# A change to a kernel

A Trainium2 kernel in raw Bass. Each change is traced through the code before it is run; then its result is given, and at the end why.

## The inputs

From the reference program:

~~~python
kernel_name = 'mk_adaln_ffn_d1_seqx_r8_d6c93b'
~~~

The reference program's inputs, by name, type and shape:

~~~text
x: float32 [8, 128, 128]
itok_B_0_8: int32 [8]
L0_cond_W1: float32 [10, 128, 32]
L0_cond_b1: float32 [10, 32]
L0_cond_W2: float32 [10, 32, 128]
L0_cond_b2: float32 [10, 128]
L0_cond_gamma: float32 [10, 128]
L0_cond_beta: float32 [10, 128]
L0_ffn_router_w: float32 [8, 128]
L0_ffn_expert_gate: float32 [8, 128, 256]
L0_ffn_expert_up: float32 [8, 128, 256]
L0_ffn_expert_down: float32 [8, 256, 128]
L0_ffn_shared_gate: float32 [128, 256]
L0_ffn_shared_up: float32 [128, 256]
L0_ffn_shared_down: float32 [256, 128]
~~~

## The kernel

This version passes the check below. Lines that stand in the diff are not repeated here, as marked.

~~~python
from contextlib import ExitStack
import concourse.bass as bass
from concourse import mybir
from concourse.alu_op_type import AluOpType as ALU
P = 128
F32 = mybir.dt.float32
BF16 = mybir.dt.bfloat16
I32 = mybir.dt.int32
U32 = mybir.dt.uint32
ACT = mybir.ActivationFunctionType
AX_X = mybir.AxisListType.X
LN_EPS = 1e-5
def adaln_moe_kernel(nc, x, ids, w1, b1, w2, b2, gamma, beta, router_w,
                     expert_gate, expert_up, expert_down, shared_gate, shared_up, shared_down, out):
    B, S, H = x.shape
    L, _, A = w1.shape
    E, _, FF = expert_gate.shape
    K2 = FF // P
    T = B * S
    assert S == P and H == P and K2 == 2
    GROUPS = 2
    GB = B // GROUPS
    OVER = (T - P) // P
    TILES = E + OVER
    ROW = H + 1
    NO_TOKEN = 4 * T
    slots_x = nc.dram_tensor("slots_x", (TILES * P, ROW), F32, kind="Internal").ap()
    slots_r = nc.dram_tensor("slots_r", (TILES * P, H), F32, kind="Internal").ap()
    out_rows = out.rearrange("b s h -> (b s) h")
    with ExitStack() as ctx:
        def sb(name, shape, dt=F32):
            return ctx.enter_context(nc.sbuf_tensor(name, shape, dt))
        def sem(name):
            return ctx.enter_context(nc.semaphore(name))
        bank = [ctx.enter_context(nc.psum_tensor(f"bank{i}", [P, 512], F32)) for i in range(8)]
        ident = sb("ident", [P, P])
        tri = sb("tri", [P, P], BF16)
        ones = sb("ones", [P, P], BF16)
        rev = sb("rev", [P, E])
        before = sb("before", [E, E], BF16)
# ... lines 41 to 47 stand in the diff
        ids_sb = sb("ids_sb", [L, B], I32)
        w1_all = sb("w1_all", [P, L, A])
        w2_all = sb("w2_all", [A + 1, L, H])
        b1_rows = sb("b1_rows", [L, A])
        gamma_rows = sb("gamma_rows", [L, H])
        beta_rows = sb("beta_rows", [L, H])
        rw_rows = sb("rw_rows", [E, H])
        gu_sh = sb("gu_sh", [P, 2, FF])
        down_sh = sb("down_sh", [P, K2, H])
        gu_ex = sb("gu_ex", [P, E, 2 * FF])
        down_ex = sb("down_ex", [P, E, K2, H])
        lang_hot = sb("lang_hot", [L, B])
        params = sb("params", [P, 3 * B + E])
# ... lines 61 to 67 stand in the diff
        eps = sb("eps", [P, 1])
        rstd = sb("rstd", [P, B])
        z = sb("z", [P, B, H])
        nT = sb("nT", [P, B, S])
        top = sb("top", [P, B])
        score = sb("score", [P, B])
        is_top = sb("is_top", [P, B, E])
        ranked = sb("ranked", [P, B, E])
        first = sb("first", [P, B])
        hot = sb("hot", [P, B, E], BF16)
        over_k = sb("over_k", [E, OVER])
        over_n = sb("over_n", [E, 1], BF16)
        base = sb("base", [P, B])
        place_hot = sb("place_hot", [P, B, E])
        place = sb("place", [P, B])
        slot_fix = sb("slot_fix", [P, B])
        shift_hot = sb("shift_hot", [P, B, E])
        shift = sb("shift", [P, B])
        shifted = sb("shifted", [P, B])
        slot = sb("slot", [P, B], U32)
        past = sb("past", [1, OVER, E - 1])
        over_ex_f = sb("over_ex_f", [1, OVER])
        over_ex = sb("over_ex", [1, OVER], I32)
        x_rows = sb("x_rows", [P, B, ROW])
        sg = sb("sg", [P, 2, 512])
        hs = sb("hs", [P, K2, T])
        r_rows = sb("r_rows", [P, B, H])
        slot_x = sb("slot_x", [P, TILES, ROW])
# ... lines 96 to 113 stand in the diff
        slot_done, over_ex_done = sem("slot_done"), sem("over_ex_done")
        n_ps, x_rows_done = sem("n_ps"), sem("x_rows_done")
        fill_x, fill_r, x_out, r_out = sem("fill_x"), sem("fill_r"), sem("x_out"), sem("r_out")
        sg_ps, su_ps, sg_done, hs_done = sem("sg_ps"), sem("su_ps"), sem("sg_done"), sem("hs_done")
        sd_ps, r_done = sem("sd_ps"), sem("r_done")
        X_PIECES = [(0, 1), (1, 4), (4, 9), (9, TILES)]
        R_PIECES = [(0, 4), (4, TILES)]
        slot_x_in = [sem(f"slot_x_in{i}") for i in range(len(X_PIECES))]
        slot_r_in = [sem(f"slot_r_in{i}") for i in range(len(R_PIECES))]
        exT_ps, exT_done, gu_ps, eg_done = sem("exT_ps"), sem("exT_done"), sem("gu_ps"), sem("eg_done")
        eh_done, ehT_ps, ehT_done = sem("eh_done"), sem("ehT_ps"), sem("ehT_done")
        y_ps, y_done = sem("y_ps"), sem("y_done")
        y_out = [sem(f"y_out{i}") for i in range(4)]
        def piece_of(pieces, j):
# ... lines 128 to 133 stand in the diff
                regs = [engine.alloc_register(f"{row.name}_{k}") for k in range(i, min(i + 4, n))]
                engine.reg_load(regs, row[0:1, i:i + len(regs)])
                values += [engine.snap(r, min_val=0, max_val=high) for r in regs]
            return values
        block = ctx.enter_context(nc.Block())
        @block.sync
# ... lines 140 to 148 stand in the diff
            sp.dma_start(rw_rows[:], router_w).then_inc(par_in, 16)
            sp.wait_ge(dve_const, 2)
            sp.dma_start(slots_x.rearrange("(j p) w -> p j w", p=P),
                         empty_row[:].unsqueeze(1).to_broadcast([P, TILES, ROW])).then_inc(fill_x, 16)
            sp.dma_start(gu_sh[:, 0, :], shared_gate).then_inc(sh_in, 16)
            sp.dma_start(gu_sh[:, 1, :], shared_up).then_inc(sh_in, 16)
            sp.dma_start(down_sh[:], shared_down.rearrange("(k p) h -> p k h", p=P)).then_inc(sh_in, 16)
            sp.dma_start(slots_r.rearrange("(j p) h -> p j h", p=P),
                         empty_row[:, 0:H].unsqueeze(1).to_broadcast([P, TILES, H])).then_inc(fill_r, 16)
            sp.dma_start(gu_ex[:, :, 0:FF], expert_gate.rearrange("e d f -> d e f")).then_inc(gu_in, 16)
            sp.dma_start(gu_ex[:, :, FF:2 * FF], expert_up.rearrange("e d f -> d e f")).then_inc(gu_in, 16)
            sp.dma_start(down_ex[:], expert_down.rearrange("e (k p) h -> p e k h", p=P)).then_inc(down_in, 16)
            sp.wait_ge(x_out, 16 * B)
            for i, (a, b) in enumerate(X_PIECES):
                sp.dma_start(slot_x[:, a:b, :], slots_x[a * P:b * P, :].rearrange("(j p) w -> p j w", p=P)
                             ).then_inc(slot_x_in[i], 16)
            sp.wait_ge(r_out, 16 * B)
            for i, (a, b) in enumerate(R_PIECES):
                sp.dma_start(slot_r[:, a:b, :], slots_r[a * P:b * P, :].rearrange("(j p) h -> p j h", p=P)
                             ).then_inc(slot_r_in[i], 16)
        @block.gpsimd
        def _(pool):
            nc.gpsimd.memset(ident[:], 0.0).then_inc(pool_const, 1)
            pool.wait_ge(pool_const, 1)
            nc.gpsimd.affine_select(out=ident[:], in_=ident[:], compare_op=ALU.not_equal, fill=1.0, base=0,
                                    pattern=[[-1, P]], channel_multiplier=1).then_inc(pool_const, 1)
            nc.gpsimd.iota(lang_no[:], [[0, 1]], base=0, channel_multiplier=1,
                           allow_small_or_imprecise_dtypes=True).then_inc(pool_const, 1)
# ... lines 177 to 184 stand in the diff
            nc.gpsimd.affine_select(out=tri[:], in_=tri[:], compare_op=ALU.is_gt, fill=0.0, base=0,
                                    pattern=[[1, P]], channel_multiplier=-1).then_inc(pool_const, 1)
            nc.gpsimd.affine_select(out=before[:], in_=before[:], compare_op=ALU.is_gt, fill=0.0, base=0,
                                    pattern=[[1, E]], channel_multiplier=-1).then_inc(pool_const, 1)
            nc.gpsimd.iota(rev[:], [[-1, E]], base=E, channel_multiplier=0,
                           allow_small_or_imprecise_dtypes=True).then_inc(pool_const, 1)
            nc.gpsimd.iota(behind[:], [[-P, E]], base=P * (E - 1), channel_multiplier=0,
                           allow_small_or_imprecise_dtypes=True).then_inc(pool_const, 1)
            nc.gpsimd.iota(thresholds[:], [[P, OVER]], base=P, channel_multiplier=0,
                           allow_small_or_imprecise_dtypes=True).then_inc(pool_const, 1)
            nc.gpsimd.iota(bounds[:], [[P, OVER], [-P, E - 1]], base=P * (E - 2), channel_multiplier=0,
                           allow_small_or_imprecise_dtypes=True).then_inc(pool_const, 1)
            nc.gpsimd.iota(x_rows[:, :, H].bitcast(I32), [[P, B]], base=0, channel_multiplier=1).then_inc(pool_const, 1)
            pool.wait_ge(pool_const, 12)
            pool.wait_ge(fill_x, 16)
            pool.wait_ge(slot_done, 1)
            for b in range(B):
                pool.wait_ge(x_rows_done, b + 1)
                nc.gpsimd.indirect_dma_start(
                    out=slots_x, out_offset=bass.IndirectOffsetOnAxis(ap=slot[:, b:b + 1], axis=0),
                    in_=x_rows[:, b, :], in_offset=None).then_inc(x_out, 16)
            pool.wait_ge(fill_r, 16)
            for b in range(B):
                pool.wait_ge(r_done, b // GB + 1)
                nc.gpsimd.indirect_dma_start(
                    out=slots_r, out_offset=bass.IndirectOffsetOnAxis(ap=slot[:, b:b + 1], axis=0),
                    in_=r_rows[:, b, :], in_offset=None).then_inc(r_out, 16)
            for j in range(TILES):
                pool.wait_ge(slot_x_in[piece_of(X_PIECES, j)], 16)
                pool.wait_ge(y_done, j + 1)
                nc.gpsimd.indirect_dma_start(
                    out=out_rows,
                    out_offset=bass.IndirectOffsetOnAxis(ap=slot_x[:, j, H:H + 1].bitcast(U32), axis=0),
                    in_=y[:, j % 4, :], in_offset=None, bounds_check=T - 1, oob_is_err=False,
                ).then_inc(y_out[j % 4], 16)
            for i in range(4):
                pool.wait_ge(y_out[i], 16 * len(range(i, TILES, 4)))
        @block.tensor
# ... lines 223 to 275 stand in the diff
                last.then_inc(n_ps, 1)
            pe.wait_ge(pool_const, 12)
            pe.wait_ge(dve_const, 3)
            pe.wait_ge(hot_done, 1)
            for b in range(B):
                last = nc.tensor.matmul(bank[7][0:E, 0:1], hot[:, b, :], ones[:, 0:1], start=(b == 0), stop=(b == B - 1))
            last.then_inc(count_ps, 1)
            nc.tensor.matmul(bank[2][:, 0:B * E], tri[:], hot[:], start=True, stop=False, skip_group_check=True)
            for b in range(B - 1):
                last = nc.tensor.matmul(bank[2][:, (b + 1) * E:B * E], ones[:],
                                        hot[:, b:b + 1, :].to_broadcast([P, B - 1 - b, E]),
                                        start=False, stop=(b == B - 2), skip_group_check=True)
            last.then_inc(pos_ps, 1)
            nc.tensor.matmul(bank[5][:, 0:E], ones[0:1, :], behind[:], start=True, stop=False)
            pe.wait_ge(over_n_done, 1)
            nc.tensor.matmul(bank[5][:, 0:E], over_n[:].to_broadcast([E, P]), before[:],
                             start=False, stop=True).then_inc(shift_ps, 1)
            pe.wait_ge(sh_in, 48)
            for s in range(GROUPS):
                for k in range(K2):
                    i = s * K2 + k
                    if i >= 2:
                        pe.wait_ge(hs_done, i - 1)
                    for u in range(2):
                        nc.tensor.matmul(bank[SH_BANKS[k][u]][:], gu_sh[:, u, k * P:(k + 1) * P],
                                         nT[:, s * GB:(s + 1) * GB, :], start=True, stop=True
                                         ).then_inc(su_ps if u else sg_ps, 1)
            for g in range(GROUPS):
                pe.wait_ge(hs_done, K2 * (g + 1))
                pe.wait_ge(x_rows_done, GB * (g + 1))
                for b in range(g * GB, (g + 1) * GB):
                    for k in range(K2):
                        last = nc.tensor.matmul(bank[3 + 3 * g][:, (b % GB) * H:(b % GB + 1) * H],
                                                hs[:, k, b * S:(b + 1) * S], down_sh[:, k, :],
                                                start=(k == 0), stop=(k == K2 - 1))
                last.then_inc(sd_ps, 1)
            def turn_x(j):
                pe.wait_ge(slot_x_in[piece_of(X_PIECES, j)], 16)
# ... lines 314 to 344 stand in the diff
            pe.wait_ge(hs_done, K2 * GROUPS)
            pe.wait_ge(r_done, GROUPS)
            for j in range(TILES + 2):
# ... lines 348 to 364 stand in the diff
                act.wait_ge(xT_ps, g + 1)
# ... lines 366 to 384 stand in the diff
            for b in range(B):
                act.wait_ge(n_ps, b // GB + 1)
                nc.scalar.activation(x_rows[:, b, 0:H], bank[3 + 3 * (b // GB)][:, (b % GB) * H:(b % GB + 1) * H], ACT.Copy,
                                     scale=score[:, b:b + 1]).then_inc(x_rows_done, 1)
            for i in range(GROUPS * K2):
                act.wait_ge(sg_ps, i + 1)
                if i >= 2:
                    act.wait_ge(hs_done, i - 1)
                nc.scalar.activation(sg[:, i % 2, :], bank[SH_BANKS[i % K2][0]][:], ACT.Silu).then_inc(sg_done, 1)
            def x_evacuate(j):
                act.wait_ge(exT_ps, j + 1)
                if j >= 2:
                    act.wait_ge(gu_ps, j - 1)
# ... lines 398 to 409 stand in the diff
            nc.vector.memset(eps[:], LN_EPS).then_inc(warm_set, 1)
            nc.vector.memset(hT[A:A + 1, :, :], 1.0).then_inc(dve_const, 1)
            nc.vector.memset(empty_row[:, 0:H], 0.0)
            nc.vector.memset(empty_row[:, H:ROW].bitcast(I32), NO_TOKEN).then_inc(dve_const, 1)
            nc.vector.memset(ones[:], 1.0).then_inc(dve_const, 1)
# ... lines 415 to 432 stand in the diff
            def normalize(g):
                dve.wait_ge(std_done, g + 1)
# ... lines 435 to 448 stand in the diff
            nc.vector.tensor_reduce(top[:], logits, AX_X, ALU.max).then_inc(top_done, 1)
            dve.wait_ge(top_done, 1)
            nc.vector.tensor_tensor(is_top[:], logits, top[:].unsqueeze(2).to_broadcast([P, B, E]),
                                    ALU.is_equal).then_inc(route, 1)
            dve.wait_ge(route, 1)
            nc.vector.tensor_tensor(ranked[:], is_top[:], rev[:].unsqueeze(1).to_broadcast([P, B, E]),
                                    ALU.mult).then_inc(route, 1)
            dve.wait_ge(route, 2)
            nc.vector.tensor_reduce(first[:], ranked[:], AX_X, ALU.max).then_inc(route, 1)
            dve.wait_ge(route, 3)
            nc.vector.tensor_tensor(hot[:], ranked[:], first[:].unsqueeze(2).to_broadcast([P, B, E]),
                                    ALU.is_equal).then_inc(hot_done, 1)
            nc.vector.tensor_scalar(base[:], first[:], -float(P), float(P * E), ALU.mult, ALU.add).then_inc(route, 1)
            dve.wait_ge(count_ps, 1)
            nc.vector.tensor_scalar(over_k[:], thresholds[:], bank[7][0:E, 0:1], None, ALU.is_lt, ALU.add,
                                    accum_out=over_n[:]).then_inc(over_n_done, 1)
            dve.wait_ge(pos_ps, 1)
            dve.wait_ge(hot_done, 1)
            before_me = bank[2][:, 0:B * E].rearrange("p (b e) -> p b e", b=B)
            nc.vector.tensor_tensor(place_hot[:], before_me, hot[:], ALU.mult).then_inc(pos_read, 1)
            dve.wait_ge(pos_read, 1)
            nc.vector.tensor_reduce(place[:], place_hot[:], AX_X, ALU.add).then_inc(route, 1)
            dve.wait_ge(shift_ps, 1)
            nc.vector.tensor_tensor(shift_hot[:], hot[:], bank[5][:, 0:E].unsqueeze(1).to_broadcast([P, B, E]),
                                    ALU.mult).then_inc(route, 1)
            dve.wait_ge(route, 5)
            nc.vector.tensor_tensor(slot_fix[:], place[:], base[:], ALU.add).then_inc(route, 1)
            dve.wait_ge(route, 6)
            nc.vector.tensor_reduce(shift[:], shift_hot[:], AX_X, ALU.add).then_inc(route, 1)
            dve.wait_ge(route, 8)
            nc.vector.scalar_tensor_tensor(out=shifted[:], in0=place[:], scalar=float(P), in1=shift[:],
                                           op0=ALU.is_ge, op1=ALU.mult).then_inc(route, 1)
            dve.wait_ge(route, 9)
            nc.vector.tensor_tensor(slot[:], slot_fix[:], shifted[:], ALU.add).then_inc(slot_done, 1)
            nc.vector.tensor_tensor(past[:], bank[5][0:1, 1:E].unsqueeze(1).to_broadcast([1, OVER, E - 1]), bounds[:],
                                    ALU.is_le).then_inc(route, 1)
            dve.wait_ge(route, 10)
            nc.vector.tensor_reduce(over_ex_f[:], past[:], AX_X, ALU.add).then_inc(route, 1)
            dve.wait_ge(route, 11)
            nc.vector.tensor_copy(over_ex[:], over_ex_f[:]).then_inc(over_ex_done, 1)
            for i in range(GROUPS * K2):
                s, k = i // K2, i % K2
                dve.wait_ge(sg_done, i + 1)
                dve.wait_ge(su_ps, i + 1)
                nc.vector.tensor_tensor(hs[:, k, s * 512:(s + 1) * 512], sg[:, i % 2, :], bank[SH_BANKS[k][1]][:],
                                        ALU.mult).then_inc(hs_done, 1)
            for g in range(GROUPS):
                dve.wait_ge(sd_ps, g + 1)
                nc.vector.tensor_tensor(r_rows[:, g * GB:(g + 1) * GB, :], bank[3 + 3 * g][:],
# ... lines 498 to 506 stand in the diff
                dve.wait_ge(slot_r_in[piece_of(R_PIECES, j)], 16)
                if j >= 4:
                    dve.wait_ge(y_out[j % 4], 16 * (j // 4))
# ... lines 510 to 525 stand in the diff
        "L0_ffn_shared_gate", "L0_ffn_shared_up", "L0_ffn_shared_down"]
def kernel(**inputs):
    import numpy as _np
    import concourse.bacc as _bacc
    from concourse import mybir as _mybir
    from concourse.bass_utils import run_bass_kernel_spmd as _run
    nc = _bacc.Bacc("TRN2", target_bir_lowering=False, num_devices=1)
    arrays, args = {}, []
    for name in _INS:
        a = _np.ascontiguousarray(inputs[name])
        arrays[f"in_{name}_dram"] = a
        args.append(nc.dram_tensor(f"in_{name}_dram", a.shape, _mybir.dt.from_np(a.dtype), kind="ExternalInput").ap())
    out = nc.dram_tensor("out_dram", inputs["x"].shape, _mybir.dt.float32, kind="ExternalOutput").ap()
    adaln_moe_kernel(nc, *args, out)
    r = _run(nc, [arrays], core_ids=[0])
    return r.results[0]["out_dram"]
~~~

## The check

Each version is built for the chip and then run in the instruction-level simulator with its race detector on. The run must end, and the outputs must be finite and agree with the reference within bounds. A version can fail by a data race, a semaphore race, a deadlock, NaN or inf, wrong values, a read of memory that it has not written, or a refusal by the build. The simulator fills memory that was never written with NaN and refuses most reads of bytes that still belong to an earlier tile.

## Change 1, to the kernel above

~~~diff
--- before.py
+++ after.py
@@ -41,7 +41,7 @@
         behind = sb("behind", [1, E], BF16)
         thresholds = sb("thresholds", [E, OVER])
         bounds = sb("bounds", [1, OVER, E - 1])
-        warm = sb("warm", [P, 512], BF16)
+        warm = sb("warm", [P, P], BF16)
         lang_no = sb("lang_no", [P, 1])
         empty_row = sb("empty_row", [P, ROW])
         x_tok = sb("x_tok", [P, B, H])
@@ -61,7 +61,6 @@
         w1_sel = sb("w1_sel", [P, B, A])
         xT = sb("xT", [P, B, S])
         hT = sb("hT", [A + 1, B, S])
-        v = sb("v", [P, B, H])
         stats = sb("stats", [P, B, 6])
         mv = sb("mv", [P, B, 2])
         std = sb("std", [P, B])
@@ -96,18 +95,19 @@
         slot_r = sb("slot_r", [P, TILES, H])
         exT = sb("exT", [P, 2, P])
         eg = sb("eg", [P, 2, FF])
-        eh = sb("eh", [P, 2, FF])
+        eh = sb("eh", [P, 3, FF])
         ehT = sb("ehT", [P, 2, K2, P])
         y = sb("y", [P, 4, H])
-        x_in = [sem(f"x_in{i}") for i in range(3)]
-        ids_in, w1_in, w2_in, par_in = sem("ids_in"), sem("w1_in"), sem("w2_in"), sem("par_in")
+        x_in = [sem(f"x_in{i}") for i in range(2)]
+        ids_in, b1_in, w1_in, w2_in, par_in = sem("ids_in"), sem("b1_in"), sem("w1_in"), sem("w2_in"), sem("par_in")
         sh_in, gu_in, down_in = sem("sh_in"), sem("gu_in"), sem("down_in")
         pool_const, dve_const = sem("pool_const"), sem("dve_const")
         lang_hot_done, params_ps, params_done = sem("lang_hot_done"), sem("params_ps"), sem("params_done")
-        w1_sel_done, xT_ps, xT_done = sem("w1_sel_done"), sem("xT_ps"), sem("xT_done")
-        hT_ps, hT_done, ad_ps, v_done = sem("hT_ps"), sem("hT_done"), sem("ad_ps"), sem("v_done")
+        w1_even, w1_odd, xT_ps, xT_done = sem("w1_even"), sem("w1_odd"), sem("xT_ps"), sem("xT_done")
+        hT_ps, hT_even, hT_odd, v_ps = sem("hT_ps"), sem("hT_even"), sem("hT_odd"), sem("v_ps")
         stats_done, mv_done, std_done, rstd_done = sem("stats_done"), sem("mv_done"), sem("std_done"), sem("rstd_done")
-        z_done, zT_ps, nT_done = sem("z_done"), sem("zT_ps"), sem("nT_done")
+        z_done, zT_ps = sem("z_done"), sem("zT_ps")
+        nT_done = [sem(f"nT_done{g}") for g in range(2)]
         logits_ps, top_done, score_done = sem("logits_ps"), sem("top_done"), sem("score_done")
         route, hot_done, pos_ps, pos_read = sem("route"), sem("hot_done"), sem("pos_ps"), sem("pos_read")
         count_ps, over_n_done, shift_ps, warm_set = sem("count_ps"), sem("over_n_done"), sem("shift_ps"), sem("warm_set")
@@ -128,6 +128,10 @@
             return next(i for i, (a, b) in enumerate(pieces) if a <= j < b)
         EX_X, EX_GU, EX_H, EX_Y = (2, 5), (0, 1), (4, 7), (3, 6)
         SH_BANKS = [(0, 1), (4, 7)]
+        def h_place(b):
+            bk = bank[(2, 3, 6, 7)[2 * (b // GB) + b % 2]]
+            at = (b % GB) // 2
+            return bk[0:A, at * S:(at + 1) * S]
         def load_numbers(engine, row, n, high):
             values = []
             for i in range(0, n, 4):
@@ -140,9 +144,10 @@
         def _(sp):
             xr = x.rearrange("b s h -> s b h")
             sp.dma_start(ids_sb[:], ids.rearrange("(a b) -> a b", a=1).to_broadcast([L, B])).then_inc(ids_in, 16)
-            sp.dma_start(x_tok[:, 0:2, :], xr[:, 0:2, :]).then_inc(x_in[0], 16)
-            sp.dma_start(w1_all[:], w1.rearrange("l h a -> h l a")).then_inc(w1_in, 16)
-            sp.dma_start(x_tok[:, 4:8, :], xr[:, 4:8, :]).then_inc(x_in[2], 16)
+            sp.dma_start(x_tok[:, 0:GB, :], xr[:, 0:GB, :]).then_inc(x_in[0], 16)
+            sp.dma_start(x_tok[:, GB:B, :], xr[:, GB:B, :]).then_inc(x_in[1], 16)
+            sp.dma_start(b1_rows[:], b1).then_inc(b1_in, 16)
+            sp.dma_start(w2_all[0:A, :, :], w2.rearrange("l a h -> a l h")).then_inc(w2_in, 16)
             sp.dma_start(w2_all[A:A + 1, :, :], b2.rearrange("(a l) h -> a l h", a=1)).then_inc(w2_in, 16)
             sp.dma_start(gamma_rows[:], gamma).then_inc(par_in, 16)
             sp.dma_start(beta_rows[:], beta).then_inc(par_in, 16)
@@ -177,8 +182,8 @@
             pool.wait_ge(ids_in, 16)
             lang = load_numbers(nc.gpsimd, ids_sb, B, L - 1)
             pool.wait_ge(w1_in, 16)
-            for b in range(B):
-                nc.gpsimd.tensor_copy(w1_sel[:, b:b + 1, :], w1_all[:, bass.ds(lang[b], 1), :]).then_inc(w1_sel_done, 1)
+            for b in range(0, B, 2):
+                nc.gpsimd.tensor_copy(w1_sel[:, b:b + 1, :], w1_all[:, bass.ds(lang[b], 1), :]).then_inc(w1_even, 1)
             nc.gpsimd.memset(tri[:], 1.0).then_inc(pool_const, 1)
             nc.gpsimd.memset(before[:], float(P)).then_inc(pool_const, 1)
             pool.wait_ge(pool_const, 5)
@@ -223,53 +228,65 @@
         def _(pe):
             def keep_warm(n):
                 for _ in range(n):
-                    nc.tensor.matmul(bank[7][:], warm[:, 0:P], warm[:], start=True, stop=True)
+                    nc.tensor.matmul(bank[7][:], warm[:], warm[:].unsqueeze(1).to_broadcast([P, 4, P]), start=True, stop=True)
             pe.wait_ge(warm_set, 1)
-            keep_warm(6)
+            keep_warm(7)
             pe.wait_ge(pool_const, 2)
             for g in range(GROUPS):
-                for b in range(g * GB, (g + 1) * GB):
-                    if b in (0, 2, 4):
-                        pe.wait_ge(x_in[b // 2], 16)
+                pe.wait_ge(x_in[g], 16)
+                for b in range(g * GB, (g + 1) * GB):
                     last = nc.tensor.transpose(bank[g][:, (b % GB) * S:(b % GB + 1) * S], x_tok[:, b, :], ident[:])
                 last.then_inc(xT_ps, 1)
+            lang = load_numbers(nc.tensor, ids_sb, B, L - 1)
+            keep_warm(1)
+            for g in range(GROUPS):
+                pe.wait_ge(xT_done, g + 1)
+                for b in range(g * GB, (g + 1) * GB):
+                    nc.tensor.matmul(bank[4 + g][:, (b % GB) * H:(b % GB + 1) * H], xT[:, b, :], ident[:],
+                                     start=(b % GB == 0), stop=False, skip_group_check=True)
+            for g in range(GROUPS):
+                for b in [*range(g * GB, (g + 1) * GB, 2), *range(g * GB + 1, (g + 1) * GB, 2)]:
+                    pe.wait_ge(w1_odd if b % 2 else w1_even, b // 2 + 1)
+                    last = nc.tensor.matmul(h_place(b), w1_sel[:, b, :], xT[:, b, :], start=True, stop=True)
+                    if b % GB >= GB - 2:
+                        last.then_inc(hT_ps, 1)
                 if g == 0:
-                    keep_warm(3)
-            for g in range(GROUPS):
-                pe.wait_ge(xT_done, g + 1)
-                for b in range(g * GB, (g + 1) * GB):
-                    pe.wait_ge(w1_sel_done, b + 1)
-                    last = nc.tensor.matmul(bank[2 + g][0:A, (b % GB) * S:(b % GB + 1) * S], w1_sel[:, b, :],
-                                            xT[:, b, :], start=True, stop=True)
-                last.then_inc(hT_ps, 1)
-                if g == 0:
-                    pe.wait_ge(par_in, 64)
+                    pe.wait_ge(b1_in, 16)
                     pe.wait_ge(lang_hot_done, 1)
-                    nc.tensor.matmul(bank[6][0:A, 2 * B:3 * B], b1_rows[:], lang_hot[:], start=True, stop=True)
-                    nc.tensor.matmul(bank[6][:, 0:B], gamma_rows[:], lang_hot[:], start=True, stop=True)
-                    nc.tensor.matmul(bank[6][:, B:2 * B], beta_rows[:], lang_hot[:], start=True, stop=True)
-                    nc.tensor.transpose(bank[6][:, 3 * B:3 * B + E], rw_rows[:], ident[0:E, 0:E]).then_inc(params_ps, 1)
-            lang = load_numbers(nc.tensor, ids_sb, B, L - 1)
+                    nc.tensor.matmul(bank[0][0:A, 2 * B:3 * B], b1_rows[:], lang_hot[:], start=True, stop=True
+                                     ).then_inc(params_ps, 1)
             pe.wait_ge(w2_in, 32)
             pe.wait_ge(dve_const, 1)
             for g in range(GROUPS):
                 for b in range(g * GB, (g + 1) * GB):
-                    pe.wait_ge(hT_done, b + 1)
+                    pe.wait_ge(hT_odd if b % 2 else hT_even, b // 2 + 1)
                     last = nc.tensor.matmul(bank[4 + g][:, (b % GB) * H:(b % GB + 1) * H], hT[:, b, :],
-                                            w2_all[:, bass.ds(lang[b], 1), :], start=True, stop=True)
-                last.then_inc(ad_ps, 1)
+                                            w2_all[:, bass.ds(lang[b], 1), :], start=False, stop=(b % GB == GB - 1),
+                                            skip_group_check=True)
+                last.then_inc(v_ps, 1)
+            pe.wait_ge(par_in, 48)
+            pe.wait_ge(params_done, 1)
+            nc.tensor.matmul(bank[0][:, 0:B], gamma_rows[:], lang_hot[:], start=True, stop=True)
+            nc.tensor.matmul(bank[0][:, B:2 * B], beta_rows[:], lang_hot[:], start=True, stop=True)
+            nc.tensor.transpose(bank[0][:, 3 * B:3 * B + E], rw_rows[:], ident[0:E, 0:E]).then_inc(params_ps, 1)
             keep_warm(8)
+            pe.wait_ge(params_done, 2)
+            def router(g):
+                for b in range(g * GB, (g + 1) * GB):
+                    pe.wait_ge(nT_done[g], b % GB + 1)
+                    last = nc.tensor.matmul(bank[2][:, b * E:(b + 1) * E], nT[:, b, :], params[:, 3 * B:3 * B + E],
+                                            start=True, stop=True)
+                return last
             for g in range(GROUPS):
                 for b in range(g * GB, (g + 1) * GB):
                     pe.wait_ge(z_done, b + 1)
                     last = nc.tensor.transpose(bank[g][:, (b % GB) * S:(b % GB + 1) * S], z[:, b, :], ident[:])
                 last.then_inc(zT_ps, 1)
-                keep_warm(5)
-            for b in range(B):
-                pe.wait_ge(nT_done, b + 1)
-                last = nc.tensor.matmul(bank[2][:, b * E:(b + 1) * E], nT[:, b, :], params[:, 3 * B:3 * B + E],
-                                        start=True, stop=True)
-            last.then_inc(logits_ps, 1)
+                if g == 0:
+                    keep_warm(3)
+            router(0)
+            keep_warm(1)
+            router(1).then_inc(logits_ps, 1)
             for g in range(GROUPS):
                 for b in range(g * GB, (g + 1) * GB):
                     last = nc.tensor.transpose(bank[3 + 3 * g][:, (b % GB) * H:(b % GB + 1) * H], nT[:, b, :], ident[:])
@@ -314,31 +331,43 @@
                 if j >= 2:
                     pe.wait_ge(exT_done, j - 1)
                 nc.tensor.transpose(bank[EX_X[j % 2]][:, 0:P], slot_x[:, j, 0:H], ident[:]).then_inc(exT_ps, 1)
-            def gate_up(j, e):
+            def gate_up(j):
                 pe.wait_ge(exT_done, j + 1)
                 if j >= 2:
                     pe.wait_ge(eh_done, j - 1)
-                nc.tensor.matmul(bank[EX_GU[j % 2]][:], exT[:, j % 2, :], gu_ex[:, bass.ds(e, 1), :],
-                                 start=True, stop=True).then_inc(gu_ps, 1)
+                if j < E:
+                    for i in range(2 * K2):
+                        last = nc.tensor.matmul(bank[EX_GU[j % 2]][:, i * P:(i + 1) * P],
+                                                gu_ex[:, j, i * P:(i + 1) * P], exT[:, j % 2, :], start=True, stop=True)
+                else:
+                    last = nc.tensor.matmul(bank[EX_GU[j % 2]][:], exT[:, j % 2, :], gu_ex[:, bass.ds(expert[j], 1), :],
+                                            start=True, stop=True)
+                last.then_inc(gu_ps, 1)
             def turn_h(j):
+                o = j - E
                 pe.wait_ge(eh_done, j + 1)
-                if j >= 2:
-                    pe.wait_ge(ehT_done, j - 1)
+                if o >= 2:
+                    pe.wait_ge(ehT_done, o - 1)
                 for k in range(K2):
-                    last = nc.tensor.transpose(bank[EX_H[j % 2]][:, k * P:(k + 1) * P], eh[:, j % 2, k * P:(k + 1) * P],
+                    last = nc.tensor.transpose(bank[EX_H[j % 2]][:, k * P:(k + 1) * P], eh[:, j % 3, k * P:(k + 1) * P],
                                                ident[:])
                 last.then_inc(ehT_ps, 1)
-            def down(j, e):
-                pe.wait_ge(ehT_done, j + 1)
+            def down(j):
+                if j < E:
+                    pe.wait_ge(eh_done, j + 1)
+                else:
+                    pe.wait_ge(ehT_done, j - E + 1)
                 if j >= 2:
                     pe.wait_ge(y_done, j - 1)
                 for k in range(K2):
-                    last = nc.tensor.matmul(bank[EX_Y[j % 2]][:, 0:H], ehT[:, j % 2, k, :], down_ex[:, bass.ds(e, 1), k, :],
+                    hidden = eh[:, j % 3, k * P:(k + 1) * P] if j < E else ehT[:, j % 2, k, :]
+                    last = nc.tensor.matmul(bank[EX_Y[j % 2]][:, 0:H], hidden, down_ex[:, bass.ds(expert[j], 1), k, :],
                                             start=(k == 0), stop=(k == K2 - 1))
                 last.then_inc(y_ps, 1)
             expert = list(range(E))
             pe.wait_ge(over_ex_done, 1)
             expert += [nc.tensor.value_load(over_ex[0:1, i:i + 1], min_val=0, max_val=E - 1) for i in range(OVER)]
+            keep_warm(14)
             turn_x(0)
             pe.wait_ge(gu_in, 32)
             pe.wait_ge(down_in, 16)
@@ -348,17 +377,14 @@
                 if j + 1 < TILES:
                     turn_x(j + 1)
                 if j < TILES:
-                    gate_up(j, expert[j])
+                    gate_up(j)
                 if 2 <= j:
-                    down(j - 2, expert[j - 2])
-                if 1 <= j <= TILES:
+                    down(j - 2)
+                if E <= j - 1 < TILES:
                     turn_h(j - 1)
         @block.scalar
         def _(act):
-            xr = x.rearrange("b s h -> s b h")
-            act.dma_start(x_tok[:, 2:4, :], xr[:, 2:4, :]).then_inc(x_in[1], 16)
-            act.dma_start(w2_all[0:A, :, :], w2.rearrange("l a h -> a l h")).then_inc(w2_in, 16)
-            act.dma_start(b1_rows[:], b1).then_inc(par_in, 16)
+            act.dma_start(w1_all[:], w1.rearrange("l h a -> h l a")).then_inc(w1_in, 16)
             act.wait_ge(warm_set, 2)
             nc.scalar.activation(std[:, 0:1], eps[:], ACT.Sqrt)
             for g in range(GROUPS):
@@ -366,19 +392,19 @@
                 nc.scalar.activation(xT[:, g * GB:(g + 1) * GB, :], bank[g][:], ACT.Copy).then_inc(xT_done, 1)
             act.wait_ge(params_done, 1)
             for g in range(GROUPS):
-                act.wait_ge(hT_ps, g + 1)
-                for b in range(g * GB, (g + 1) * GB):
-                    nc.scalar.activation(hT[0:A, b, :], bank[2 + g][0:A, (b % GB) * S:(b % GB + 1) * S], ACT.Relu,
-                                         bias=params[0:A, 2 * B + b:2 * B + b + 1]).then_inc(hT_done, 1)
-            act.wait_ge(params_done, 2)
+                act.wait_ge(hT_ps, 2 * g + 1)
+                for b in range(g * GB, (g + 1) * GB, 2):
+                    nc.scalar.activation(hT[0:A, b, :], h_place(b), ACT.Relu,
+                                         bias=params[0:A, 2 * B + b:2 * B + b + 1]).then_inc(hT_even, 1)
             for g in range(GROUPS):
                 act.wait_ge(mv_done, (g + 1) * GB)
                 nc.scalar.activation(std[:, g * GB:(g + 1) * GB], mv[:, g * GB:(g + 1) * GB, 1], ACT.Sqrt, bias=eps[:]
                                      ).then_inc(std_done, 1)
-                act.wait_ge(zT_ps, g + 1)
-                for b in range(g * GB, (g + 1) * GB):
-                    nc.scalar.activation(nT[:, b, :], bank[g][:, (b % GB) * S:(b % GB + 1) * S], ACT.Identity,
-                                         scale=params[:, b:b + 1], bias=params[:, B + b:B + b + 1]).then_inc(nT_done, 1)
+            act.wait_ge(params_done, 2)
+            act.wait_ge(zT_ps, 1)
+            for b in range(GB):
+                nc.scalar.activation(nT[:, b, :], bank[0][:, b * S:(b + 1) * S], ACT.Identity,
+                                     scale=params[:, b:b + 1], bias=params[:, B + b:B + b + 1]).then_inc(nT_done[0], 1)
             act.wait_ge(top_done, 1)
             nc.scalar.activation(score[:], top[:], ACT.Sigmoid).then_inc(score_done, 1)
             act.wait_ge(score_done, 1)
@@ -398,12 +424,12 @@
                 nc.scalar.activation(exT[:, j % 2, :], bank[EX_X[j % 2]][:, 0:P], ACT.Copy).then_inc(exT_done, 1)
             x_evacuate(0)
             for j in range(TILES):
+                if j + 1 < TILES:
+                    x_evacuate(j + 1)
                 act.wait_ge(gu_ps, j + 1)
                 if j >= 2:
                     act.wait_ge(eh_done, j - 1)
                 nc.scalar.activation(eg[:, j % 2, :], bank[EX_GU[j % 2]][:, 0:FF], ACT.Silu).then_inc(eg_done, 1)
-                if j + 1 < TILES:
-                    x_evacuate(j + 1)
         @block.vector
         def _(dve):
             nc.vector.memset(warm[:], 0.0).then_inc(warm_set, 1)
@@ -415,18 +441,23 @@
             dve.wait_ge(ids_in, 16)
             dve.wait_ge(pool_const, 3)
             nc.vector.tensor_scalar(lang_hot[:], ids_sb[:], lang_no[0:L, :], None, ALU.is_equal).then_inc(lang_hot_done, 1)
+            lang = load_numbers(nc.vector, ids_sb, B, L - 1)
+            dve.wait_ge(w1_in, 16)
+            for b in range(1, B, 2):
+                nc.vector.tensor_copy(w1_sel[:, b:b + 1, :], w1_all[:, bass.ds(lang[b], 1), :]).then_inc(w1_odd, 1)
             dve.wait_ge(params_ps, 1)
-            nc.vector.tensor_copy(params[0:A, 2 * B:3 * B], bank[6][0:A, 2 * B:3 * B]).then_inc(params_done, 1)
-            nc.vector.tensor_copy(params[:, 0:2 * B], bank[6][:, 0:2 * B])
-            nc.vector.tensor_copy(params[:, 3 * B:3 * B + E], bank[6][:, 3 * B:3 * B + E]).then_inc(params_done, 1)
-            def add_x(g):
-                dve.wait_ge(ad_ps, g + 1)
-                nc.vector.tensor_tensor(v[:, g * GB:(g + 1) * GB, :], bank[4 + g][:],
-                                        x_tok[:, g * GB:(g + 1) * GB, :], ALU.add).then_inc(v_done, 1)
+            nc.vector.tensor_copy(params[0:A, 2 * B:3 * B], bank[0][0:A, 2 * B:3 * B]).then_inc(params_done, 1)
+            dve.wait_ge(params_done, 1)
+            for g in range(GROUPS):
+                dve.wait_ge(hT_ps, 2 * g + 2)
+                for b in range(g * GB + 1, (g + 1) * GB, 2):
+                    nc.vector.tensor_scalar(hT[0:A, b, :], h_place(b), params[0:A, 2 * B + b:2 * B + b + 1], 0.0,
+                                            ALU.add, ALU.max).then_inc(hT_odd, 1)
             def statistics(g):
-                dve.wait_ge(v_done, g + 1)
-                for b in range(g * GB, (g + 1) * GB):
-                    nc.vector.bn_stats(stats[:, b, :], v[:, b, :]).then_inc(stats_done, 1)
+                dve.wait_ge(v_ps, g + 1)
+                for b in range(g * GB, (g + 1) * GB):
+                    nc.vector.bn_stats(stats[:, b, :], bank[4 + g][:, (b % GB) * H:(b % GB + 1) * H]
+                                       ).then_inc(stats_done, 1)
                 for b in range(g * GB, (g + 1) * GB):
                     dve.wait_ge(stats_done, b + 1)
                     nc.vector.bn_aggr(mv[:, b, :], stats[:, b, :]).then_inc(mv_done, 1)
@@ -435,14 +466,21 @@
                 nc.vector.reciprocal(rstd[:, g * GB:(g + 1) * GB], std[:, g * GB:(g + 1) * GB]).then_inc(rstd_done, 1)
                 dve.wait_ge(rstd_done, g + 1)
                 for b in range(g * GB, (g + 1) * GB):
-                    nc.vector.tensor_scalar(z[:, b, :], v[:, b, :], mv[:, b, 0:1], rstd[:, b:b + 1],
-                                            ALU.subtract, ALU.mult).then_inc(z_done, 1)
-            add_x(0)
+                    nc.vector.tensor_scalar(z[:, b, :], bank[4 + g][:, (b % GB) * H:(b % GB + 1) * H],
+                                            mv[:, b, 0:1], rstd[:, b:b + 1], ALU.subtract, ALU.mult).then_inc(z_done, 1)
             statistics(0)
-            add_x(1)
+            dve.wait_ge(params_ps, 2)
+            nc.vector.tensor_copy(params[:, 0:2 * B], bank[0][:, 0:2 * B])
+            nc.vector.tensor_copy(params[:, 3 * B:3 * B + E], bank[0][:, 3 * B:3 * B + E]).then_inc(params_done, 1)
+            statistics(1)
             normalize(0)
-            statistics(1)
             normalize(1)
+            dve.wait_ge(params_done, 2)
+            dve.wait_ge(zT_ps, 2)
+            for b in range(GB, B):
+                nc.vector.tensor_scalar(nT[:, b, :], bank[1][:, (b % GB) * S:(b % GB + 1) * S],
+                                        params[:, b:b + 1], params[:, B + b:B + b + 1], ALU.mult, ALU.add
+                                        ).then_inc(nT_done[1], 1)
             dve.wait_ge(logits_ps, 1)
             dve.wait_ge(pool_const, 12)
             logits = bank[2][:, 0:B * E].rearrange("p (b e) -> p b e", b=B)
@@ -498,9 +536,12 @@
                                         x_tok[:, g * GB:(g + 1) * GB, :], ALU.add).then_inc(r_done, 1)
             def gated(j):
                 dve.wait_ge(eg_done, j + 1)
-                if j >= 2:
-                    dve.wait_ge(ehT_ps, j - 1)
-                nc.vector.tensor_tensor(eh[:, j % 2, :], eg[:, j % 2, :], bank[EX_GU[j % 2]][:, FF:2 * FF],
+                if j >= 3:
+                    if j - 3 < E:
+                        dve.wait_ge(y_ps, j - 2)
+                    else:
+                        dve.wait_ge(ehT_ps, j - 3 - E + 1)
+                nc.vector.tensor_tensor(eh[:, j % 3, :], eg[:, j % 2, :], bank[EX_GU[j % 2]][:, FF:2 * FF],
                                         ALU.mult).then_inc(eh_done, 1)
             def finish(j):
                 dve.wait_ge(y_ps, j + 1)
@@ -510,16 +551,16 @@
                 nc.vector.tensor_tensor(y[:, j % 4, :], bank[EX_Y[j % 2]][:, 0:H], slot_r[:, j, :],
                                         ALU.add).then_inc(y_done, 1)
             def h_evacuate(j):
-                dve.wait_ge(ehT_ps, j + 1)
-                if j >= 2:
+                dve.wait_ge(ehT_ps, j - E + 1)
+                if j - E >= 2:
                     dve.wait_ge(y_ps, j - 1)
                 nc.vector.tensor_copy(ehT[:, j % 2, :, :], bank[EX_H[j % 2]][:, 0:FF]).then_inc(ehT_done, 1)
-            for j in range(1, TILES + 3):
-                if j <= TILES:
-                    gated(j - 1)
-                if 2 <= j < TILES + 2:
+            for j in range(TILES + 2):
+                if j >= 2:
                     finish(j - 2)
-                if j <= TILES:
+                if j < TILES:
+                    gated(j)
+                if E <= j - 1 < TILES:
                     h_evacuate(j - 1)
 _INS = ["x", "itok_B_0_8", "L0_cond_W1", "L0_cond_b1", "L0_cond_W2", "L0_cond_b2", "L0_cond_gamma", "L0_cond_beta",
         "L0_ffn_router_w", "L0_ffn_expert_gate", "L0_ffn_expert_up", "L0_ffn_expert_down",
~~~

### Trace

1. The diff in order.
- `warm` shrinks to [P, P], `v` goes, `eh` gets 3 slots.
- `x_in` has 2 entries. New semaphores are `b1_in`, `w1_even`, `w1_odd`, `hT_even`, `hT_odd`, `v_ps` and a list `nT_done`.
- `h_place(b)` spreads h over banks 2, 3, 6, 7.
- SP loads x in two halves, plus b1 and w2; ACT loads w1.
- Pool copies even `w1_sel` slices and DVE the odd ones.
- PE: warm matmuls are reshaped, `load_numbers` moves up, x is added into banks 4 and 5 by identity matmuls, parameters move to bank 0, and the router is split by group.
- Expert tiles j < E compute the hidden layer already transposed; only tiles from E on use `turn_h`.
- ACT takes even relu and nT group 0; DVE takes odd relu, statistics from PSUM and nT group 1.
- `gated`, `finish` and `h_evacuate` are reordered.

2. Shapes and input waits. B = 8, GB = 4, T = 1024, OVER = 7. `par_in` now has gamma, beta and router rows: 3 × 16 = 48, matching `pe.wait_ge(par_in, 48)`. `w2_in` gets w2 and b2, 32. `b1_in` 16 is awaited before the b1 matmul. `x_in[g]` covers 4 batches each. `warm[:].unsqueeze(1).to_broadcast([P, 4, P])` gives 512 moving columns. All counts agree.

3. Moved read: `lang = load_numbers(nc.tensor, ids_sb, B, L - 1)` on PE. The old place stood behind `pe.wait_ge(lang_hot_done, 1)`, and DVE signals that only after `dve.wait_ge(ids_in, 16)`. The new place stands after the x transposes. The question is what orders it with the DMA into `ids_sb`.
 - PE's waits before it are `warm_set` ≥ 1, `pool_const` ≥ 2, `x_in[0]` ≥ 16 and `x_in[1]` ≥ 16.
 - `warm_set` 1 can come from DVE's first memset, ahead of any ids wait.
 - `pool_const` 2 comes from the `ident` memset and its `affine_select`; Pool's own `pool.wait_ge(ids_in, 16)` follows later.
 - `x_in` belongs to other DMAs. They are issued by SP after the ids DMA, but the Trainium skill's DMA page says completion is not FIFO per issuing engine.
 - The printed body of `load_numbers` holds `alloc_register`, `reg_load` and `snap`, with no wait.
 So PE's `reg_load` of `ids_sb[0:1, 0:4]` and the ids DMA write have no `ids_in` wait between them. The later `lang_hot_done` wait comes too late for this read. DVE's new load is different: it stands after `dve.wait_ge(ids_in, 16)`.

4. h and relu. For g = 0 PE goes b = 0, 2, 1, 3 and increments `hT_ps` at 2 and 3, so 1 means evens and 2 means odds; for g = 1, 3 and 4. ACT waits 2g + 1 and DVE 2g + 2. Evens sit in banks 2 and 6, odds in 3 and 7, so no reader shares a bank with the next writes. Per-b waits for b = 6 and 7 are both 4, and each semaphore gets 4 increments. `keep_warm(1)` writes bank 7 before h does; `keep_warm(8)` follows waits on all `hT_odd`. Closed.

5. Accumulation in banks 4 and 5. The identity matmul at b % GB = 0 has `start=True`, which clears the bank's bits; b = 1 to 3 with `start=False` overwrite cleared columns. The later w2 matmuls use `start=False` and add. Nothing writes these banks between, so v = x + ada. `bn_stats` waits for `v_ps` g + 1, and `z` reads the same bank; the bank's next use follows PE's wait for `z_done` 8.

6. Bank 0 parameters. b1 goes in after `xT_done` 2. DVE copies it and signals `params_done` 1, which PE awaits before gamma, beta and router rows; `params_ps` 2 releases the two DVE copies. `pe.wait_ge(params_done, 2)` precedes the z transposes into bank 0. DVE is at `statistics(0)` before its `params_ps` 2 wait, and PE needs only relu results to get there, so no cycle forms.

7. nT. ACT reads bank 0 after `zT_ps` 1, DVE bank 1 after `zT_ps` 2, each with its own `nT_done[g]` counted to 4. `router(1)` signals `logits_ps` after all eight matmuls. Values match the old scale and bias.

8. Expert tiles. For j < E the four matmuls give gate chunks in columns 0–255 and up chunks in 256–511, features on partitions and tokens on columns. `eh` can then be the stationary operand of `down`, which contracts features chunk by chunk. For j = 3, `gated` waits `y_ps` 1, tile 0's down; for j = E + 3 it waits `ehT_ps` 1. Each frees slot j % 3 properly.

9. Progress of the expert loops. At trip j PE does `gate_up(j)` (needs `gated(j-2)`), `down(j-2)`, then `turn_h(j-1)` (needs `gated(j-1)`). DVE does `finish(j-2)`, `gated(j)`, `h_evacuate(j-1)`. The first overflow tile E is turned at j = E + 1, evacuated in that trip and used by `down` at E + 2. The last, TILES − 1, is turned at j = TILES and finished at TILES + 1. ACT now runs `x_evacuate(j+1)` before silu j, and PE has issued `turn_x(j+1)` before `gate_up(j)`. No loop of waits appears. `keep_warm(14)` in bank 7 follows `hs_done` 4, which covers DVE's reads of that bank.

10. Weighing. Steps 4 to 9 close. Step 3 leaves the language-number load on PE without a wait on `ids_in`, the semaphore of the DMA that writes `ids_sb`. The ids DMA is issued first and small, so the bytes may well have landed in time, giving right values; the missing `ids_in` wait is there on every schedule, though. The forecast is a data race reported on `ids_sb`. What remains uncertain is whether the detector counts such register loads or treats one queue's DMAs as ordered.

Verdict before the run: it fails with a data race (chance of passing: 21 in 100).

### Result

The version passed the check.

## Why change 1 passed

A near version failed with a semaphore race:

~~~text
SemaphoreRace: PE (I-350) waits for semaphore $105 par_in >= 16, which can be met by SP (I-55) (incremented it to 16) and also by SP (I-60) (incremented it to 64): on hardware the wait may pass after either.
~~~

From that version to this one:

~~~diff
--- before.py
+++ after.py
@@ -100,5 +100,5 @@
         y = sb("y", [P, 4, H])
         x_in = [sem(f"x_in{i}") for i in range(2)]
-        ids_in, w1_in, w2_in, par_in = sem("ids_in"), sem("w1_in"), sem("w2_in"), sem("par_in")
+        ids_in, b1_in, w1_in, w2_in, par_in = sem("ids_in"), sem("b1_in"), sem("w1_in"), sem("w2_in"), sem("par_in")
         sh_in, gu_in, down_in = sem("sh_in"), sem("gu_in"), sem("down_in")
         pool_const, dve_const = sem("pool_const"), sem("dve_const")
@@ -147,5 +147,5 @@
             sp.dma_start(x_tok[:, 0:GB, :], xr[:, 0:GB, :]).then_inc(x_in[0], 16)
             sp.dma_start(x_tok[:, GB:B, :], xr[:, GB:B, :]).then_inc(x_in[1], 16)
-            sp.dma_start(b1_rows[:], b1).then_inc(par_in, 16)
+            sp.dma_start(b1_rows[:], b1).then_inc(b1_in, 16)
             sp.dma_start(w2_all[0:A, :, :], w2.rearrange("l a h -> a l h")).then_inc(w2_in, 16)
             sp.dma_start(w2_all[A:A + 1, :, :], b2.rearrange("(a l) h -> a l h", a=1)).then_inc(w2_in, 16)
@@ -252,5 +252,5 @@
                         last.then_inc(hT_ps, 1)
                 if g == 0:
-                    pe.wait_ge(par_in, 16)
+                    pe.wait_ge(b1_in, 16)
                     pe.wait_ge(lang_hot_done, 1)
                     nc.tensor.matmul(bank[0][0:A, 2 * B:3 * B], b1_rows[:], lang_hot[:], start=True, stop=True
@@ -265,5 +265,5 @@
                                             skip_group_check=True)
                 last.then_inc(v_ps, 1)
-            pe.wait_ge(par_in, 64)
+            pe.wait_ge(par_in, 48)
             pe.wait_ge(params_done, 1)
             nc.tensor.matmul(bank[0][:, 0:B], gamma_rows[:], lang_hot[:], start=True, stop=True)
~~~

The easiest place to break was PE's early need for b1. Gamma, beta and the router rows also use `par_in`, and b1 is wanted long before them.

The near version put all four DMAs on `par_in`, and PE did `pe.wait_ge(par_in, 16)`. The message says that wait can be met by SP (I-55), which brings it to 16, and by SP (I-60), which brings it to 64; I-55 is likely the b1 load and I-60 the last router-row load. The wait therefore did not identify b1.

Here `sp.dma_start(b1_rows[:], b1).then_inc(b1_in, 16)` is the only printed increment of `b1_in`, so `pe.wait_ge(b1_in, 16)` can mean only b1. The other three are awaited in full: `pe.wait_ge(par_in, 48)`, 3 × 16. The deciding rule is in the message; the Trainium skill's DMA page agrees, since DMAs in flight on one semaphore can fill each other's count.

The remaining changes hold by the printed lines: `start=(b % GB == 0)` lets the w2 matmuls add onto x, and `eh` is released by `y_ps` for j − 3 < E and by `ehT_ps` after that.

One access stays without a printed wait on `ids_in`: PE's `load_numbers` on `ids_sb`. The checker did not report it, and the pass settles nothing about the chip.

The trace in hindsight. Step 3 decided the forecast, and step 10 turned it into a checker report. Its reading of the waits stands: before `lang = load_numbers(nc.tensor, ids_sb, B, L - 1)` PE waits for `warm_set`, `pool_const` and `x_in`, and none of these is incremented by the ids DMA. That completion is not FIFO per issuing engine, as the skill's DMA page says, also stands, but it does not by itself show this load unordered.

What was assumed is that the detector would flag this register load. The printed code does not show how the detector treats `reg_load`, so that could not be read from it; step 10 named the doubt and still gave 21. Whether the load is unchecked or ordered some other way in the simulator is not shown, and a failure on the chip was not run.

Step 2 counted `b1_in` and `par_in` correctly but did not ask why b1 has its own semaphore, which is the hazard the near version met.

To carry over. When a load is awaited earlier than others that share its semaphore, check that no later load's increment can meet the early wait, as `par_in` >= 16 allowed. A missing wait on the semaphore of the DMA that wrote what a register load reads is a risk to record, but not by itself a forecast of a detector report.
